# A change to a kernel

A Trainium2 kernel in Tile for eight cores. Each change is traced through the code before it is run; then its result is given, and at the end why.

## The reference

~~~python
import numpy as np
import jax
import jax.numpy as jnp
def _softmax(x, axis=-1):
    return jax.nn.softmax(x, axis=axis)
def _gelu(x):
    return jax.nn.gelu(x, approximate=True)
def _silu(x):
    return jax.nn.silu(x)
def _sigmoid(x):
    return jax.nn.sigmoid(x)
def _layernorm(x, axis=-1, eps=1e-05):
    m = jnp.mean(x, axis=axis, keepdims=True)
    v = jnp.var(x, axis=axis, keepdims=True)
    return (x - m) / jnp.sqrt(v + eps)
def _scatter_add(tgt, idx, src, axis=0):
    return tgt.at[idx].add(src)
def _segment_sum(src, seg, n):
    return jax.ops.segment_sum(src, seg, n)
kernel_name = 'mk_seq_preln_d1_jaxref_r8_412ad1'
def setup_float32(seed: int=0):
    np.random.seed(seed)
    _w = jnp.asarray
    def _L0_attn_setup():
        import jax, jax.numpy as jnp
        import numpy as np
        HIDDEN = 256
        N_HEADS = 16
        HEAD_DIM = HIDDEN // N_HEADS
        def rotate_half(x):
            x1, x2 = jnp.split(x, 2, axis=-1)
            return jnp.concatenate([-x2, x1], axis=-1)
        key = jax.random.key(0)
        k0, k1, k2, k3, k4 = jax.random.split(key, 5)
        B, S = (1, 256)
        scale = 1.0 / np.sqrt(HIDDEN)
        return {'hidden_states': jax.random.normal(k0, (B, S, HIDDEN), dtype=jnp.float32), 'Wq': jax.random.normal(k1, (HIDDEN, HIDDEN), dtype=jnp.float32) * scale, 'Wk': jax.random.normal(k2, (HIDDEN, HIDDEN), dtype=jnp.float32) * scale, 'Wv': jax.random.normal(k3, (HIDDEN, HIDDEN), dtype=jnp.float32) * scale, 'Wo': jax.random.normal(k4, (HIDDEN, HIDDEN), dtype=jnp.float32) * scale, 'gate': jnp.zeros((1, N_HEADS, 1, 1), dtype=jnp.float32)}
    _L0_attn_in = _L0_attn_setup()
    def _L0_ffn_setup():
        import jax, jax.numpy as jnp
        import numpy as np
        B, S, H, F, E, K = (2, 128, 256, 688, 8, 2)
        key = jax.random.key(0)
        k0, k1, k2, k3, k4 = jax.random.split(key, 5)
        x = jax.random.normal(k0, (B, S, H), dtype=jnp.float32)
        router_w = jax.random.normal(k1, (E, H), dtype=jnp.float32) * 0.02
        gate_w = jax.random.normal(k2, (E, F, H), dtype=jnp.float32) * 0.02
        up_w = jax.random.normal(k3, (E, F, H), dtype=jnp.float32) * 0.02
        down_w = jax.random.normal(k4, (E, H, F), dtype=jnp.float32) * 0.02
        return {'x': x, 'router_w': router_w, 'gate_w': gate_w, 'up_w': up_w, 'down_w': down_w}
    _L0_ffn_in = _L0_ffn_setup()
    _d = {'L0_attn_hidden_states': _L0_attn_in['hidden_states'], 'L0_attn_Wq': _L0_attn_in['Wq'], 'L0_attn_Wk': _L0_attn_in['Wk'], 'L0_attn_Wv': _L0_attn_in['Wv'], 'L0_attn_Wo': _L0_attn_in['Wo'], 'L0_attn_gate': _L0_attn_in['gate'], 'L0_ffn_router_w': _L0_ffn_in['router_w'], 'L0_ffn_gate_w': _L0_ffn_in['gate_w'], 'L0_ffn_up_w': _L0_ffn_in['up_w'], 'L0_ffn_down_w': _L0_ffn_in['down_w']}
    _x0 = _d['L0_attn_hidden_states']
    _d['L0_attn_hidden_states'] = jax.random.normal(jax.random.fold_in(jax.random.key(0), 1), (1, 1024, 256), dtype=_x0.dtype)
    del _x0
    return _d
def reference_float32(L0_attn_hidden_states, L0_attn_Wq, L0_attn_Wk, L0_attn_Wv, L0_attn_Wo, L0_attn_gate, L0_ffn_router_w, L0_ffn_gate_w, L0_ffn_up_w, L0_ffn_down_w):
    def _L0_attn_ref(hidden_states, Wq, Wk, Wv, Wo, gate):
        import jax, jax.numpy as jnp
        import numpy as np
        HIDDEN = 256
        N_HEADS = 16
        HEAD_DIM = HIDDEN // N_HEADS
        def rotate_half(x):
            x1, x2 = jnp.split(x, 2, axis=-1)
            return jnp.concatenate([-x2, x1], axis=-1)
        B, S, H = hidden_states.shape
        q = hidden_states @ Wq.T
        k = hidden_states @ Wk.T
        v = hidden_states @ Wv.T
        inv_freq = 1.0 / 10000.0 ** (jnp.arange(0, H, 2, dtype=jnp.float32) / H)
        t = jnp.arange(S, dtype=jnp.float32)
        freqs = t[:, None] * inv_freq[None, :]
        emb = jnp.concatenate([freqs, freqs], axis=-1)[None]
        cos, sin = (jnp.cos(emb), jnp.sin(emb))
        q = q * cos + rotate_half(q) * sin
        k = k * cos + rotate_half(k) * sin
        def split_heads(x):
            return x.reshape(B, S, N_HEADS, HEAD_DIM).transpose(0, 2, 1, 3)
        q, k, v = (split_heads(q), split_heads(k), split_heads(v))
        k_feat = jax.nn.elu(k) + 1.0
        memory = jnp.einsum('bhsd,bhse->bhde', k_feat, v)
        norm_term = k_feat.sum(axis=2)
        q_feat = jax.nn.elu(q) + 1.0
        mem_out = jnp.einsum('bhsd,bhde->bhse', q_feat, memory)
        denom = jnp.einsum('bhsd,bhd->bhs', q_feat, norm_term)[..., None]
        mem_out = mem_out / denom
        scale = 1.0 / jnp.sqrt(jnp.float32(HEAD_DIM))
        scores = jnp.einsum('bhqd,bhkd->bhqk', q, k) * scale
        attn = jnp.einsum('bhqk,bhkd->bhqd', jax.nn.softmax(scores, axis=-1), v)
        g = jax.nn.sigmoid(gate)
        combined = g * mem_out + (1.0 - g) * attn
        combined = combined.transpose(0, 2, 1, 3).reshape(B, S, H)
        return combined @ Wo.T
    def _L0_ffn_ref(x, router_w, gate_w, up_w, down_w):
        import jax, jax.numpy as jnp
        import numpy as np
        B, S, H, F, E, K = (2, 128, 256, 688, 8, 2)
        b, s, h = x.shape
        xf = x.reshape(-1, h)
        logits = xf @ router_w.T
        top_v, top_i = jax.lax.top_k(logits, K)
        probs = jax.nn.softmax(top_v.astype(jnp.float32), axis=-1).astype(logits.dtype)
        combine = jnp.sum(jax.nn.one_hot(top_i, E, dtype=x.dtype) * probs[..., None], axis=1)
        g = jnp.einsum('th,efh->etf', xf, gate_w)
        u = jnp.einsum('th,efh->etf', xf, up_w)
        y = jnp.einsum('etf,ehf->eth', jax.nn.silu(g) * u, down_w)
        out = jnp.einsum('te,eth->th', combine, y)
        return out.reshape(b, s, h)
    x = L0_attn_hidden_states
    x = x + _L0_attn_ref(_layernorm(x, axis=-1), L0_attn_Wq, L0_attn_Wk, L0_attn_Wv, L0_attn_Wo, L0_attn_gate)
    x = x + _L0_ffn_ref(_layernorm(x, axis=-1), L0_ffn_router_w, L0_ffn_gate_w, L0_ffn_up_w, L0_ffn_down_w)
    return x
_drawn_inputs = setup_float32
def setup_float32(seed=0):
    import zlib
    import numpy as np
    out = dict(_drawn_inputs(seed))
    spreads = {'L0_attn_gate': (0.0, 0.8)}
    factors = {'L0_ffn_router_w': 3.276,
     'L0_ffn_gate_w': 2.879,
     'L0_ffn_up_w': 2.855,
     'L0_ffn_down_w': 2.86}
    for name, (base, spread) in spreads.items():
        noise = np.random.default_rng([zlib.crc32(name.encode()), seed]).standard_normal(out[name].shape)
        drawn = base * np.exp(spread * noise) if base else spread * noise
        out[name] = jnp.asarray(drawn.astype(out[name].dtype))
    for name, factor in factors.items():
        out[name] = (out[name] * factor).astype(out[name].dtype)
    return out
def setup_inputs():
    return {k: jnp.asarray(v).astype(jnp.bfloat16) for k, v in setup_float32(0).items()}
def reference(**inputs):
    out = reference_float32(**{k: v.astype(jnp.float32) for k, v in inputs.items()})
    return jax.tree.map(lambda v: v.astype(jnp.bfloat16), out)
~~~

## The kernel

This version passes the check below. Parts that the changes do not touch are left out, as marked.

~~~python
import ml_dtypes
import numpy as np
import concourse.bass as bass
import concourse.tile as tile
from concourse import mybir
F32 = mybir.dt.float32
BF = mybir.dt.bfloat16
ALU = mybir.AluOpType
AF = mybir.ActivationFunctionType
CORES = ("core_a", "core_b", "hbm")
GROUPS = [list(range(8))]
S, H, NH, HD, E, FF = 1024, 256, 16, 16, 8, 688
T = 128
NCH = 6
CH = [128] * 5 + [48]
CAP = 64
GU = 112
BOUND = 4.0 * 78.0
def input_shard_spec():
    return {
        "L0_attn_hidden_states": (None, CORES, None),
        "L0_ffn_gate_w": (CORES, None, None),
        "L0_ffn_up_w": (CORES, None, None),
        "L0_ffn_down_w": (CORES, None, None),
    }
def _rope_table():
    inv = (1.0 / np.float32(10000.0) ** (np.arange(0, H, 2, dtype=np.float32) / np.float32(H))).astype(np.float32)
    t = np.arange(S, dtype=np.float32)
    fr = (t[:, None] * inv[None, :]).astype(np.float32).astype(np.float64)
    c, s = np.cos(fr).T, np.sin(fr).T
    tab = np.stack([c, -s, s], axis=1)
    tab = tab.reshape(128, 3, 8, T).transpose(2, 0, 1, 3)
    return np.ascontiguousarray(tab).astype(ml_dtypes.bfloat16)
def _const_table():
    p = np.arange(128)
    ident = np.eye(128)
    mask8 = (p[:, None] // HD == np.arange(8)[None, :]).astype(np.float64)
    mask4 = ((p[:, None] // HD) % 4 == np.arange(4)[None, :]).astype(np.float64)
    z = np.zeros((128, 4))
    return np.concatenate([ident, mask8, mask4, z], axis=1).astype(ml_dtypes.bfloat16)
def _slot_table():
    p = np.arange(128)
    tri = (p[:, None] < p[None, :]).astype(np.float64) - 256.0 * np.eye(128)
    iota = np.broadcast_to(np.arange(CAP) - 256.0, (128, CAP))
    return np.concatenate([tri, iota], axis=1).astype(ml_dtypes.bfloat16)
def kernel(tc: tile.TileContext, ins: dict, outs: list) -> None:
    nc = tc.nc
# ... lines 48 to 52 left out
    with tc.sbuf_pool(name="sb", bufs=1) as sp, tc.sbuf_pool(name="wk", bufs=2) as wk, tc.psum_pool(name="ps", bufs=1) as pp:
        def mtile(name, shape=(128, 512), dt=F32):
            return pp.tile(list(shape), dt, tag="m", bufs=4, name=name)
        gw, uw, dw = ins["L0_ffn_gate_w"], ins["L0_ffn_up_w"], ins["L0_ffn_down_w"]
        wn = {n: sp.tile([128, 2, H], BF, name=f"wn_{n}") for n in "qkvo"}
        xt = sp.tile([128, H], BF, name="xt")
        cst = sp.tile([128, 144], BF, name="cst")
        rope = sp.tile([128, 3, T], BF, name="rope")
        gate = sp.tile([128, NH], BF, name="gate")
        gn = sp.tile([128, NCH, H], BF, name="gn")
        un = sp.tile([128, NCH, H], BF, name="un")
        dn = sp.tile([128, 2, FF], BF, name="dn")
        rw_n = sp.tile([8, H], BF, name="rw_n")
        slot = sp.tile([128, 128 + CAP], BF, name="slot")
        def wload(eng, n):
            eng.dma_start(out=wn[n][:], in_=ins[f"L0_attn_W{n}"].rearrange("(a p) h -> p a h", p=128))
        nc.scalar.dma_start(out=cst[:], in_=cst_d[:])
        nc.sync.dma_start(out=xt[:], in_=x_d[0])
        wload(nc.sync, "k")
        wload(nc.scalar, "q")
        wload(nc.scalar, "v")
        nc.scalar.dma_start(out=gate[:], in_=ins["L0_attn_gate"].rearrange("a h b c -> a (h b c)").to_broadcast([128, NH]))
        pid = nc.sync.partition_id()
        nc.sync.dma_start(out=rope[:], in_=rope_d[bass.ds(pid, 1)].rearrange("a p c t -> (a p) c t"))
# ... lines 77 to 82 left out
        def late_loads():
            nc.vector.memset(wn["o"][:, 0, 0:1], 0.0)
            for t_, d_ in ((gn, gw), (un, uw)):
                nc.sync.dma_start(out=t_[0:48, 5], in_=d_[0, 640:688])
            wload(nc.sync, "o")
            nc.sync.dma_start(out=rw_n[:], in_=ins["L0_ffn_router_w"][:, :])
            nc.sync.dma_start(out=slot[:], in_=slot_d[:])
        ident = cst[:, 0:128]
        mask8 = cst[:, 128:136]
        zz = sp.tile([128, 512], BF, name="zz")
        nc.vector.memset(zz[:], 0.0)
        mask = sp.tile([128, 4, T], BF, name="mask")
        tab = sp.tile([128, 4], F32, name="tab")
        nc.vector.memset(tab[:, 0:2], 0.0)
        nc.vector.memset(tab[:, 2:3], -0.5)
        nc.scalar.activation(out=tab[:, 1:2], in_=tab[:, 0:1], func=AF.Exp)
        va = sp.tile([128, NH, 17], BF, name="va")
        nc.vector.memset(va[:, :, 16:17], 1.0)
        kt_all = [sp.tile([128, 8, T], BF, name=f"kt_all{j}") for j in range(2)]
        va_all = sp.tile([128, 8, NH * 17], BF, name="va_all")
        mb_all = sp.tile([128, 8, 38], BF, name="mb_all")
        pw = [4 * CH[c] + H for c in range(NCH - 1)] + [2 * GU + H]
        w_all = [sp.tile([128, 8, pw[c]], BF, name=f"w_all{c}") for c in range(NCH)]
        o_all = sp.tile([128, 8, H], BF, name="o_all")
        shared = [t[:] for t in kt_all + [va_all, mb_all] + w_all + [o_all]]
        def stats(src, tag, between=None):
            st = wk.tile([128, 6], F32, name=f"st{tag}")
            mv = wk.tile([128, 2], F32, name=f"mv{tag}")
            ve = wk.tile([128, 1], F32, name=f"ve{tag}")
            r = sp.tile([128, 1], F32, name=f"r{tag}")
            nc.vector.bn_stats(out=st[:], in_=src)
            nc.vector.bn_aggr(out=mv[:], in_=st[:])
            nc.vector.tensor_scalar(out=ve[:], in0=mv[:, 1:2], scalar1=1e-5, scalar2=None, op0=ALU.add)
            nc.gpsimd.tensor_tensor(out=r[:], in0=ve[:], in1=tab[:, 2:3], op=ALU.pow)
            return mv, r
        with tc.collective(replica_groups=GROUPS, shared_outs=shared, sems=11) as cc:
            sem_i = [0]
            def gather(dst, src):
                s = cc.sems[sem_i[0]]
                sem_i[0] += 1
                inc = cc.remote_dma_broadcast_einops(dst[:], src, remote_sem=s, repeat="R p f -> S p R f")
                cc.wait_inc(s, inc, acquire=[dst[:]])
            order = tc.manual_schedule(engines={mybir.EngineType.PE, mybir.EngineType.Activation, mybir.EngineType.DVE, mybir.EngineType.Pool})
            order.__enter__()
            xn = sp.tile([128, H], BF, name="xn")
            wbox = [mtile("wps")[:, 0:512]]
            def warm(n, cols=512):
                for _ in range(n):
                    nc.tensor.matmul(wbox[0][:, 0:cols], lhsT=zz[:, 0:128], rhs=zz[:, 0:cols], start=True, stop=True)
            mv1, r1 = stats(xt[:], "a")
            nc.vector.tensor_copy(mask[:], cst[:, 136:140].unsqueeze(2).to_broadcast([128, 4, T]))
            nc.vector.tensor_scalar(out=xn[:], in0=xt[:], scalar1=mv1[:, 0:1], scalar2=r1[:], op0=ALU.subtract, op1=ALU.mult)
            warm(6)
            wT = {}
            def wtrans(n, eng):
                ps = mtile(f"wt_{n}", (128, 1024), BF)
                for a in range(2):
                    for k in range(2):
                        nc.tensor.transpose(ps[:, k * 256 + a * 128 : k * 256 + a * 128 + 128], wn[n][:, a, k * 128 : (k + 1) * 128], ident)
                t = sp.tile([128, 2, H], BF, name=f"wT_{n}")
                nc.scalar.copy(t[:].rearrange("p k o -> p (k o)"), ps[:, 0:512])
                wT[n] = t
            wtrans("k", nc.scalar)
            wtrans("q", nc.scalar)
            gc = sp.tile([128, NH], F32, name="gc")
            ge = sp.tile([128, NH], F32, name="ge")
            nc.vector.tensor_scalar(out=gc[:], in0=gate[:], scalar1=-80.0, scalar2=None, op0=ALU.max)
            nc.scalar.activation(out=ge[:], in_=gc[:], func=AF.Exp, scale=-1.0)
            xp = mtile("xp", (128, 1024), BF)
            for k in range(2):
                nc.tensor.transpose(xp[:, k * 128 : (k + 1) * 128], xn[:, k * 128 : (k + 1) * 128], ident)
            xT = sp.tile([128, 2, T], BF, name="xT")
            nc.vector.tensor_copy(xT[:].rearrange("p k t -> p (k t)"), xp[:, 0:256])
            wtrans("v", nc.scalar)
            def proj(n):
                ps = mtile(f"pr_{n}")
                for j in range(2):
                    for k in range(2):
                        nc.tensor.matmul(ps[:, j * 128 : (j + 1) * 128], lhsT=wT[n][:, k, j * 128 : (j + 1) * 128], rhs=xT[:, k, :], start=(k == 0), stop=(k == 1))
                return ps[:, 0:256].rearrange("p (j t) -> p j t", j=2)
            rot = {n: sp.tile([128, 2, T], BF, name=f"rot{n}") for n in "kq"}
            def rotary(ps, n, j):
                t1 = wk.tile([128, T], BF, name=f"rt1{n}")
                t2 = wk.tile([128, T], BF, name=f"rt2{n}")
                nc.vector.tensor_tensor(out=t1[:], in0=ps[:, j], in1=rope[:, 0], op=ALU.mult)
                nc.vector.tensor_tensor(out=t2[:], in0=ps[:, 1 - j], in1=rope[:, 1 + j], op=ALU.mult)
                nc.vector.tensor_tensor(out=rot[n][:, j], in0=t1[:], in1=t2[:], op=ALU.add)
            qd = [sp.tile([128, 4, T], BF, name=f"qd{j}") for j in range(2)]
            def qmask(j):
                nc.vector.tensor_tensor(out=qd[j][:], in0=rot["q"][:, j : j + 1].to_broadcast([128, 4, T]), in1=mask[:], op=ALU.mult)
            kT, qT = rot["k"], rot["q"]
            def elu_pre(src, n):
                m = wk.tile([128, 2, T], BF, name=f"em{n}")
                f = wk.tile([128, 2, T], BF, name=f"ef{n}")
                nc.vector.tensor_scalar(out=m[:], in0=src[:], scalar1=0.0, scalar2=None, op0=ALU.min)
                nc.vector.tensor_scalar(out=f[:], in0=src[:], scalar1=0.0, scalar2=None, op0=ALU.max)
                return m, f
            def elu_exp(m, n):
                ex = wk.tile([128, 2, T], BF, name=f"ee{n}")
                nc.scalar.activation(out=ex[:], in_=m[:], func=AF.Exp)
                return ex
            def elu_add(f, ex, n):
                o = sp.tile([128, 2, T], BF, name=f"elu{n}")
                nc.vector.tensor_tensor(out=o[:], in0=f[:], in1=ex[:], op=ALU.add)
                return o
# ... lines 188 to 197 left out
            qsb = sp.tile([128, 2, T], BF, name="qsb")
            nc.scalar.copy(qsb[:].rearrange("p j t -> p (j t)"), qps.rearrange("p j t -> p (j t)"))
            ksb = sp.tile([128, 2, T], BF, name="ksb")
            nc.scalar.copy(ksb[:].rearrange("p j t -> p (j t)"), kps.rearrange("p j t -> p (j t)"))
            def piece_ops(c, act=False):
                f = CH[c]
                box = {}
                def first():
                    box["ps"] = mtile(f"wp{c}", (128, 1024), BF)
                def tr(i, k):
                    if not box:
                        first()
                    t_ = (gn, un)[i]
                    if f == 128:
                        lo = (2 * i + k) * f
                    else:
                        lo = k * GU + 64 * i
                    nc.tensor.transpose(box["ps"][:, lo : lo + f], t_[0:f, c, k * 128 : (k + 1) * 128], ident[0:f, 0:f])
                def trd(a):
                    lo = pw[c] - H + a * 128
                    nc.tensor.transpose(box["ps"][0:f, lo : lo + 128], dn[:, a, c * 128 : c * 128 + f], ident)
                def fin():
                    ps = box["ps"]
                    t = sp.tile([128, pw[c]], BF, name=f"wpc{c}")
                    if act:
                        nc.scalar.copy(t[:], ps[:, 0 : pw[c]])
                    elif f == 128:
                        nc.vector.tensor_copy(t[:], ps[:, 0 : pw[c]])
                    else:
                        nc.vector.memset(t[:], 0.0)
                        for k in range(2):
                            nc.vector.tensor_copy(t[:, k * GU : k * GU + 48], ps[:, k * GU : k * GU + 48])
                            nc.vector.tensor_copy(t[:, k * GU + 64 : (k + 1) * GU], ps[:, k * GU + 64 : (k + 1) * GU])
                        nc.vector.tensor_copy(t[0:f, 2 * GU :], ps[0:f, 2 * GU :][:, 0:H])
                    gather(w_all[c], t[:])
                ops = [(lambda i=i, k=k: tr(i, k)) for i in range(2) for k in range(2)] + [lambda: trd(0)]
                ops.append(lambda: (trd(1), fin()))
                return ops
            def attend_s(n):
                r, j = n % 8, n // 8
                sc = pp.tile([128, 1024], F32, tag="sc", bufs=2, name="sc")
                for a in range(2):
                    nc.tensor.matmul(sc[:, a * 512 : (a + 1) * 512], lhsT=kt_all[j][a * 64 : a * 64 + 64, r, :], rhs=qd[j][a * 64 : a * 64 + 64].rearrange("p i t -> p (i t)"), start=True, stop=True)
                return sc
            def attend_pv(n, p):
                r, j = n % 8, n // 8
                for i in range(8):
                    h = 8 * j + i
                    nc.tensor.matmul(pv[:, h * 17 : (h + 1) * 17], lhsT=p[:, i, :], rhs=va_all[:, r, h * 17 : (h + 1) * 17], start=(n == 0 and i == 0), stop=(r == 7), skip_group_check=True)
            def lin_a():
                kfp = mtile("kfp", (128, 1024), BF)
                for j in range(2):
                    nc.tensor.transpose(kfp[:, j * 128 : (j + 1) * 128], feats["k"][:, j], ident)
                nc.vector.tensor_copy(kft[:], kfp[:, 0:256])
            def lin_b():
                mps = mtile("mps")
                for j in range(2):
                    nc.tensor.matmul(mps[:, j * 136 : (j + 1) * 136], lhsT=kft[:, j * 128 : (j + 1) * 128], rhs=va[:, 8 * j : 8 * j + 8, :].rearrange("p h d -> p (h d)"), start=True, stop=True)
                mbt = wk.tile([128, 2, 8, 17], F32, name="mbt", bufs=1)
                for j in range(2):
                    nc.vector.tensor_tensor(
                        out=mbt[:, j],
                        in0=mps[:, j * 136 : (j + 1) * 136].rearrange("p (h d) -> p h d", h=8),
                        in1=mask8.unsqueeze(2).to_broadcast([128, 8, 17]),
                        op=ALU.mult,
                    )
                with nc.allow_low_precision("one term of each sum is not zero"):
                    nc.vector.tensor_reduce(out=mbc[:, 0:34].rearrange("p (j d) -> p j d", j=2), in_=mbt[:].rearrange("p j h d -> p j d h"), op=ALU.add, axis=mybir.AxisListType.X)
                gather(mb_all, mbc[:])
            def lin_c():
                ms = wk.tile([128, 2, 17], F32, name="ms", bufs=1)
                nc.vector.tensor_reduce(out=ms[:].rearrange("p j d -> p (j d)"), in_=mb_all[:, :, 0:34].rearrange("p r f -> p f r"), op=ALU.add, axis=mybir.AxisListType.X)
                for j in range(2):
                    nc.vector.tensor_tensor(out=mbx[:, j], in0=ms[:, j : j + 1].to_broadcast([128, 8, 17]), in1=mask8.unsqueeze(2).to_broadcast([128, 8, 17]), op=ALU.mult)
            def lin_d():
                mo = mtile("mo")
                for j in range(2):
                    nc.tensor.matmul(mo[:, j * 136 : (j + 1) * 136], lhsT=feats["q"][:, j], rhs=mbx[:, j].rearrange("p h d -> p (h d)"), start=True, stop=True)
                bound_b(mo)
                mo3 = mo[:, 0:272].rearrange("p (h d) -> p h d", h=NH)
                rm = wk.tile([128, NH], F32, name="rm", bufs=1)
                ra = wk.tile([128, NH], F32, name="ra", bufs=1)
                nc.vector.reciprocal(rm[:].unsqueeze(2), mo3[:, :, 16:17])
                nc.vector.tensor_tensor(out=ra[:], in0=rm[:], in1=gs[:], op=ALU.mult)
                nc.vector.tensor_tensor(out=am[:], in0=mo3[:, :, 0:16], in1=ra[:].unsqueeze(2).to_broadcast([128, NH, 16]), op=ALU.mult)
                nc.vector.tensor_reduce(out=bound[:], in_=mo[0:1, 288:304], op=ALU.max, axis=mybir.AxisListType.X)
            def lin_e():
                ps = mtile("ctm", (128, 1024), BF)
                for j in range(2):
                    nc.tensor.transpose(ps[:, j * 128 : (j + 1) * 128], am[:].rearrange("p h d -> p (h d)")[:, j * 128 : (j + 1) * 128], ident)
                nc.vector.tensor_copy(cTm[:].rearrange("p j t -> p (j t)"), ps[:, 0:256])
            def k_abs():
                nc.vector.tensor_reduce(out=mbc[:, 34:38].bitcast(F32), in_=kT[:], op=ALU.max, axis=mybir.AxisListType.X, apply_absolute_value=True)
            def q_abs():
                nc.vector.tensor_reduce(out=qab[:], in_=qT[:], op=ALU.max, axis=mybir.AxisListType.X, apply_absolute_value=True)
            def bound_a():
                nc.vector.tensor_reduce(out=gk[:], in_=mb_all[:, :, 34:38].bitcast(F32).rearrange("p r j -> p j r"), op=ALU.max, axis=mybir.AxisListType.X)
                nc.vector.tensor_tensor(out=kq[:], in0=gk[:], in1=qab[:], op=ALU.mult)
            def bound_b(mo):
                for j in range(2):
                    nc.tensor.matmul(mo[0:1, 288 + 8 * j : 296 + 8 * j], lhsT=kq[:, j : j + 1], rhs=mask8, start=True, stop=True)
            def x1_start(x1, d):
                late[f"x1{d}"] = x1
                nc.tensor.matmul(x1[:, 0:256], lhsT=ident, rhs=xt[:], start=True, stop=False)
                for j in range(2):
                    nc.tensor.matmul(x1[:, 0:256], lhsT=cTm[:, j], rhs=wT["o"][:, j, :], start=False, stop=False)
            def lin_f():
                x1_start(mtile("x10"), 0)
            def gate_math():
                nc.vector.tensor_scalar(out=gp[:], in0=ge[:], scalar1=1.0, scalar2=None, op0=ALU.add)
                nc.vector.reciprocal(gs[:], gp[:])
                nc.vector.tensor_tensor(out=og[:], in0=ge[:], in1=gs[:], op=ALU.mult)
                ogm = wk.tile([128, 2, 8], F32, name="ogm", bufs=1)
                nc.vector.tensor_tensor(out=ogm[:], in0=og[:].rearrange("p (j h) -> p j h", j=2), in1=mask8.unsqueeze(1).to_broadcast([128, 2, 8]), op=ALU.mult)
                nc.vector.tensor_reduce(out=ogf[:], in_=ogm[:], op=ALU.add, axis=mybir.AxisListType.X)
            def comb_a(j):
                pv3 = pv[:, 0:272].rearrange("p (h d) -> p h d", h=NH)[:, 8 * j : 8 * j + 8]
                rp = wk.tile([128, 8], F32, name="rp")
                nc.vector.reciprocal(rp[:].unsqueeze(2), pv3[:, :, 16:17])
                nc.vector.tensor_tensor(out=ap_[j][:], in0=pv3[:, :, 0:16], in1=rp[:].unsqueeze(2).to_broadcast([128, 8, 16]), op=ALU.mult)
            def comb_b(j):
                ps = mtile("ctp", (128, 1024), BF)
                nc.tensor.transpose(ps[:, 0:128], ap_[j][:].rearrange("p h d -> p (h d)"), ident)
                nc.vector.tensor_copy(cTp[j][:], ps[:, 0:128])
            def comb_c(j):
                for d in (0,):
                    nc.tensor.matmul(late[f"x1{d}"][:, 0:256], lhsT=cTp[j][:], rhs=wog[:, j, :], start=False, stop=(j == 1))
            gp = sp.tile([128, NH], F32, name="gp")
            gs = sp.tile([128, NH], F32, name="gs")
            og = sp.tile([128, NH], F32, name="og")
            ogf = sp.tile([128, 2], F32, name="ogf")
            mbc = sp.tile([128, 38], BF, name="mbc")
            qab = sp.tile([128, 2], F32, name="qab")
            gk = sp.tile([128, 2], F32, name="gk")
            kq = sp.tile([128, 2], BF, name="kq")
            bound = sp.tile([1, 1], F32, name="bound")
            kft = sp.tile([128, 256], BF, name="kft")
            mbx = sp.tile([128, 2, 8, 17], BF, name="mbx")
            am = sp.tile([128, NH, 16], BF, name="am")
            cTm = sp.tile([128, 2, T], BF, name="cTm")
            ap_ = [sp.tile([128, 8, 16], BF, name=f"ap{j}") for j in range(2)]
            cTp = [sp.tile([128, T], BF, name=f"cTp{j}") for j in range(2)]
            wog = sp.tile([128, 2, H], BF, name="wog")
            late = {}
            feats = {}
            rwc = sp.tile([8, H], BF, name="rwc")
            def center():
                st = wk.tile([8, 6], F32, name="strw", bufs=1)
                mv = wk.tile([8, 2], F32, name="mvrw", bufs=1)
                nc.vector.bn_stats(out=st[:], in_=rw_n[:])
                nc.vector.bn_aggr(out=mv[:], in_=st[:])
                nc.vector.tensor_scalar(out=rwc[:], in0=rw_n[:], scalar1=mv[:, 0:1], scalar2=None, op0=ALU.subtract)
            def wo_ops():
                box = {}
                def tr(a, k):
                    if not box:
                        box["ps"] = mtile("wt_o", (128, 1024), BF)
                    nc.tensor.transpose(box["ps"][:, k * 256 + a * 128 : k * 256 + a * 128 + 128], wn["o"][:, a, k * 128 : (k + 1) * 128], ident)
                def rt():
                    for k in range(2):
                        nc.tensor.transpose(box["ps"][:, 512 + k * 8 : 512 + (k + 1) * 8], rwc[:, k * 128 : (k + 1) * 128], ident[0:8, 0:8])
                    t = sp.tile([128, 528], BF, name="wT_o")
                    nc.vector.tensor_copy(t[:], box["ps"][:, 0:528])
                    wT["o"] = t[:, 0:512].rearrange("p (k o) -> p k o", k=2)
                    wT["r"] = t[:, 512:528].rearrange("p (k e) -> p k e", k=2)
                    for j in range(2):
                        nc.vector.tensor_scalar(out=wog[:, j], in0=wT["o"][:, j], scalar1=ogf[:, j : j + 1], scalar2=None, op0=ALU.mult)
                return [(lambda a=a, k=k: tr(a, k)) for a in range(2) for k in range(2)] + [rt]
            pv = mtile("pv")
            warm(3)
            for op in piece_ops(0, True):
                op()
            rotary(qps, "q", 0)
            qmask(0)
            rotary(ksb, "k", 1)
            gather(kt_all[1], kT[:, 1])
            km, kfl = elu_pre(kT, "k")
            gate_math()
            warm(3)
            scs = {0: attend_s(0), 1: attend_s(1)}
            def q_second():
                rotary(qsb, "q", 1)
                qmask(1)
            def q_feat():
                late["qm"] = elu_pre(qT, "q")
            p1, p2, p3, p4, p5 = (piece_ops(c) for c in range(1, NCH))
            wo = wo_ops()
            plan = [
                [lin_a, k_abs, center] + p1[4:5],
                [lin_b] + p1[5:] + p2[:2],
                p2[2:5],
                p2[5:] + [q_second] + p3[:2],
                p3[2:5] + [q_feat, q_abs],
                p3[5:] + p4[:2],
                p4[2:5],
                p4[5:] + wo[:2],
                [lambda: comb_a(0)] + wo[2:5],
                [lin_c] + p5[:2] + [lambda: comb_b(0)],
                p5[2:4] + [bound_a],
                [lin_d],
                p5[4:6],
                [lin_e],
                [lin_f],
                [lambda: comb_c(0)],
            ]
            for n in range(16):
                p = wk.tile([128, 8, T], BF, name="p", bufs=3)
                nc.scalar.activation(out=p[:].rearrange("p h t -> p (h t)"), in_=scs.pop(n)[:], func=AF.Exp, scale=0.25)
# ... lines 406 to 409 left out
                if n == 0:
                    ke = elu_exp(km, "k")
                    feats["k"] = elu_add(kfl, ke, "k")
                    for op in p1[:4]:
                        op()
                if n + 2 < 16:
# ... lines 416 to 424 left out
            wbox[0] = pp.tile([128, 1024], F32, tag="sc", bufs=2, name="wps2")[:, 0:512]
# ... lines 426 to 431 left out
            x1b = sp.tile([128, H], BF, name="x1b")
            nc.scalar.copy(x1b[:], x1[:, 0:256])
            acc = sp.tile([128, H], F32, name="acc")
# ... lines 435 to 438 left out
            for k in range(2):
                nc.tensor.transpose(xp2[:, k * 128 : (k + 1) * 128], x1b[:, k * 128 : (k + 1) * 128], ident)
            x1T = sp.tile([128, 2, T], BF, name="x1T")
            nc.vector.tensor_copy(x1T[:].rearrange("p k t -> p (k t)"), xp2[:, 0:256])
# ... lines 443 to 447 left out
            mx = wk.tile([128, 8], F32, name="mx")
            nc.vector.max(out=mx[:], in_=lg[:, 0:8])
            sel = sp.tile([128, 8], BF, name="sel")
            nc.vector.tensor_scalar(out=sel[:], in0=lg[:, 0:8], scalar1=mx[:, 1:2], scalar2=None, op0=ALU.is_ge)
            ps_ = mtile("pos")
            nc.tensor.matmul(ps_[:, 0:8], lhsT=slot[:, 0:128], rhs=sel[:], start=True, stop=True)
            nc.tensor.matmul(ps_[0:1, 8:16], lhsT=va[:, 0, 16:17], rhs=sel[:], start=True, stop=True)
            lgs = sp.tile([128, 8], F32, name="lgs")
            nc.vector.tensor_copy(lgs[:], lg[:, 0:8])
            xn2 = sp.tile([128, H], BF, name="xn2")
            nc.vector.tensor_scalar(out=xn2[:], in0=x1b[:], scalar1=mv2[:, 0:1], scalar2=r2[:], op0=ALU.subtract, op1=ALU.mult)
            warm(3, 256)
            oh = sp.tile([128, E, CAP], BF, name="oh")
            xg_ps = [mtile(f"xg_ps{hf}") for hf in range(2)]
            xg = [sp.tile([128, 2, 4, CAP], BF, name=f"xg{hf}") for hf in range(2)]
            for hf in range(2):
                es = slice(4 * hf, 4 * hf + 4)
                nc.vector.tensor_tensor(out=oh[:, es], in0=slot[:, 128 : 128 + CAP].unsqueeze(1).to_broadcast([128, 4, CAP]), in1=ps_[:, 4 * hf : 4 + 4 * hf].unsqueeze(2).to_broadcast([128, 4, CAP]), op=ALU.is_equal)
            for hf in range(2):
                es = slice(4 * hf, 4 * hf + 4)
                for k in range(2):
                    nc.tensor.matmul(xg_ps[hf][:, k * 256 : (k + 1) * 256], lhsT=xn2[:, k * 128 : (k + 1) * 128], rhs=oh[:, es].rearrange("p e s -> p (e s)"), start=True, stop=True)
                if hf == 0:
                    nc.scalar.copy(xg[hf][:].rearrange("p k e s -> p (k e s)"), xg_ps[hf][:])
                else:
                    nc.vector.tensor_copy(xg[hf][:].rearrange("p k e s -> p (k e s)"), xg_ps[hf][:])
            def weights():
                nbr = wk.tile([128, 1], F32, name="nbr")
                nb = wk.tile([128, 1], F32, name="nb")
                nc.vector.tensor_scalar(out=nb[:], in0=mx[:, 0:1], scalar1=mx[:, 1:2], scalar2=-0.5, op0=ALU.add, op1=ALU.mult)
                nc.vector.tensor_tensor(out=nbr[:], in0=nb[:], in1=r2[:], op=ALU.mult)
                th = wk.tile([128, 8], F32, name="th")
                nc.scalar.activation(out=th[:], in_=lgs[:], func=AF.Tanh, bias=nbr[:], scale=r2[:])
                t5 = wk.tile([128, 8], F32, name="t5")
                nc.vector.tensor_scalar(out=t5[:], in0=th[:], scalar1=0.5, scalar2=0.5, op0=ALU.mult, op1=ALU.add)
                nc.vector.tensor_tensor(out=cw[:], in0=sel[:], in1=t5[:], op=ALU.mult)
            def flags():
                cm = wk.tile([1, 1], F32, name="cm", bufs=1)
                f1 = wk.tile([1, 1], F32, name="f1", bufs=1)
                f2 = wk.tile([1, 1], F32, name="f2", bufs=1)
                nc.vector.tensor_reduce(out=cm[:], in_=ps_[0:1, 8:16], op=ALU.max, axis=mybir.AxisListType.X)
                nc.vector.tensor_scalar(out=f1[:], in0=cm[:], scalar1=CAP + 0.5, scalar2=None, op0=ALU.is_gt)
                nc.vector.tensor_scalar(out=f2[:], in0=bound[:], scalar1=BOUND, scalar2=None, op0=ALU.is_gt)
                nc.vector.tensor_tensor(out=flag[:], in0=f1[:], in1=f2[:], op=ALU.max)
            flag = sp.tile([1, 1], mybir.dt.int32, name="flag")
            def weights_oh():
                nc.vector.tensor_tensor(out=ohc[:], in0=oh[:], in1=cw[:].unsqueeze(2).to_broadcast([128, E, CAP]), op=ALU.mult)
            def weights_T():
                ps = lgT[:]
                for i in range(4):
                    nc.tensor.transpose(ps[:, i * 128 : (i + 1) * 128], ohc[:, 2 * i : 2 * i + 2].rearrange("p e s -> p (e s)"), ident)
                nc.scalar.copy(ohT[:].rearrange("p i t -> p (i t)"), ps[:, 0:512])
            cw = sp.tile([128, 8], F32, name="cw")
            ohc = sp.tile([128, E, CAP], BF, name="ohc")
            ohT = sp.tile([128, 4, T], BF, name="ohT")
            y = [pp.tile([128, 4, H], F32, tag="sc", bufs=2, name=f"y{i}") for i in range(2)]
            hh = {}
            def gate_up(c):
# ... lines 506 to 513 left out
                sg = wk.tile([128, 512], BF, name="sg", bufs=3)
                nc.scalar.activation(out=sg[0:f], in_=g[0:f], func=AF.Silu)
                hh[c] = wk.tile([128, E, CAP], BF, name="hh", bufs=3)
                nc.vector.tensor_tensor(out=hh[c][0:f].rearrange("p e t -> p (e t)"), in0=sg[0:f], in1=u[0:f], op=ALU.mult)
            def down(c, es=range(E)):
                f = CH[c]
                for e in es:
                    lo = (e % 2) * CAP
                    nc.tensor.matmul(y[e // 4][lo : lo + CAP, (e // 2) % 2], lhsT=hh[c][0:f, e, :], rhs=w_all[c][0:f, e, pw[c] - H :], start=(c == 0 and e % 4 < 2), stop=(c == NCH - 1), skip_group_check=True)
            def last_gate_up():
                c = NCH - 1
                sg = wk.tile([128, 512], BF, name="sg", bufs=3)
                hh[c] = wk.tile([128, E, CAP], BF, name="hh", bufs=3)
                for hf in range(2):
                    gu = mtile("gu")
                    for e in range(4):
                        for k in range(2):
                            nc.tensor.matmul(gu[0:GU, e * CAP : (e + 1) * CAP], lhsT=w_all[c][:, 4 * hf + e, k * GU : (k + 1) * GU], rhs=xg[hf][:, k, e, :], start=(k == 0), stop=(k == 1))
                    cols = slice(hf * 256, (hf + 1) * 256)
                    nc.scalar.activation(out=sg[0:48, cols], in_=gu[0:48, 0:256], func=AF.Silu)
                    nc.vector.tensor_tensor(out=hh[c][0:48, 4 * hf : 4 * hf + 4].rearrange("p e t -> p (e t)"), in0=sg[0:48, cols], in1=gu[64:GU, 0:256], op=ALU.mult)
# ... lines 535 to 548 left out
            ysb = [sp.tile([128, 2, H], BF, name=f"ysb{i}") for i in range(2)]
# ... lines 550 to 556 left out
            ob = sp.tile([128, H], BF, name="ob")
            def careful():
                aps = wk.tile([128, NH, 16], BF, name="c_ap", bufs=1)
                for h in range(NH):
                    j, a, i = h // 8, (h % 8) // 4, h % 4
                    sc = pp.tile([128, 1024], F32, tag="sc", bufs=2, name="c_sc")
                    for b in range(2):
                        nc.tensor.matmul(sc[:, b * 512 : (b + 1) * 512], lhsT=qd[j][a * 64 : a * 64 + 64, i], rhs=kt_all[j][a * 64 : a * 64 + 64, 4 * b : 4 * b + 4].rearrange("p r t -> p (r t)"), start=True, stop=True)
                    sm = wk.tile([128, 1], F32, name="c_sm")
                    nm = wk.tile([128, 1], F32, name="c_nm")
                    nc.vector.tensor_reduce(out=sm[:], in_=sc[:], op=ALU.max, axis=mybir.AxisListType.X)
                    nc.vector.tensor_scalar(out=nm[:], in0=sm[:], scalar1=-0.25, scalar2=None, op0=ALU.mult)
                    pr = wk.tile([128, 1024], BF, name="c_p")
# ... lines 570 to 573 left out
                    pts = wk.tile([128, 1024], BF, name="c_pts")
# ... lines 575 to 578 left out
                    rp = wk.tile([128, 1], F32, name="c_rp")
# ... lines 580 to 585 left out
                for j in range(2):
                    ps = mtile("c_ct", (128, 1024), BF)
                    nc.tensor.transpose(ps[:, 0:128], aps[:, 8 * j : 8 * j + 8].rearrange("p h d -> p (h d)"), ident)
                    ct = wk.tile([128, T], BF, name="c_cts")
                    nc.vector.tensor_copy(ct[:], ps[:, 0:128])
                    nc.tensor.matmul(x1s[:, 0:256], lhsT=ct[:], rhs=wog[:, j, :], start=False, stop=(j == 1))
                cacc = wk.tile([128, H], F32, name="c_acc", bufs=1)
                nc.vector.tensor_copy(cacc[:], x1s[:, 0:256])
                st = wk.tile([128, 6], F32, name="c_st", bufs=1)
                mv = wk.tile([128, 2], F32, name="c_mv", bufs=1)
                ve = wk.tile([128, 1], F32, name="c_ve", bufs=1)
                rs = wk.tile([128, 1], F32, name="c_rs", bufs=1)
# ... lines 598 to 601 left out
                cx = wk.tile([128, H], BF, name="c_xn", bufs=1)
# ... lines 603 to 606 left out
                cxT = wk.tile([128, 2, T], BF, name="c_xT", bufs=1)
# ... lines 608 to 611 left out
                cls = wk.tile([128, 8], F32, name="c_lgs", bufs=1)
                cmx = wk.tile([128, 8], F32, name="c_mx", bufs=1)
                cnb = wk.tile([128, 1], F32, name="c_nb", bufs=1)
                cth = wk.tile([128, 8], F32, name="c_th", bufs=1)
                ccw = wk.tile([128, 8], F32, name="c_cw", bufs=1)
# ... lines 617 to 622 left out
                for q4 in range(2):
                    cy = pp.tile([128, 4, H], F32, tag="sc", bufs=2, name="c_y")
                    for c in range(NCH):
# ... lines 626 to 632 left out
                        sg = wk.tile([128, 512], BF, name="c_sg")
                        nc.scalar.activation(out=sg[0:f], in_=gu[0][0:f], func=AF.Silu)
                        ch = wk.tile([128, 4, T], BF, name="c_h")
# ... lines 636 to 651 left out
~~~

## The check

Each version is built for the chip and then run in the instruction-level simulator with its race detector on. The run must end, and the outputs must be finite and agree with the reference within bounds. A version can fail by a data race, a semaphore race, a deadlock, NaN or inf, wrong values, a read of memory that it has not written, or a refusal by the build. The simulator fills memory that was never written with NaN and refuses most reads of bytes that still belong to an earlier tile. Tile gives a tile its slot at its first write; tiles of one tag take their slots in the order in which the code first writes them, while other ready work may be reordered; a deadlock over slots is found when the kernel is built.

## Change 1, to the kernel above

~~~diff
--- before.py
+++ after.py
@@ -36,8 +36,7 @@
     ident = np.eye(128)
     mask8 = (p[:, None] // HD == np.arange(8)[None, :]).astype(np.float64)
     mask4 = ((p[:, None] // HD) % 4 == np.arange(4)[None, :]).astype(np.float64)
-    z = np.zeros((128, 4))
-    return np.concatenate([ident, mask8, mask4, z], axis=1).astype(ml_dtypes.bfloat16)
+    return np.concatenate([ident, mask8, np.zeros((128, 8)), mask8, mask4, np.zeros((128, 4))], axis=1).astype(ml_dtypes.bfloat16)
 def _slot_table():
     p = np.arange(128)
     tri = (p[:, None] < p[None, :]).astype(np.float64) - 256.0 * np.eye(128)
@@ -56,7 +55,7 @@
         gw, uw, dw = ins["L0_ffn_gate_w"], ins["L0_ffn_up_w"], ins["L0_ffn_down_w"]
         wn = {n: sp.tile([128, 2, H], BF, name=f"wn_{n}") for n in "qkvo"}
         xt = sp.tile([128, H], BF, name="xt")
-        cst = sp.tile([128, 144], BF, name="cst")
+        cst = sp.tile([128, 160], BF, name="cst")
         rope = sp.tile([128, 3, T], BF, name="rope")
         gate = sp.tile([128, NH], BF, name="gate")
         gn = sp.tile([128, NCH, H], BF, name="gn")
@@ -100,7 +99,7 @@
         nc.vector.memset(va[:, :, 16:17], 1.0)
         kt_all = [sp.tile([128, 8, T], BF, name=f"kt_all{j}") for j in range(2)]
         va_all = sp.tile([128, 8, NH * 17], BF, name="va_all")
-        mb_all = sp.tile([128, 8, 38], BF, name="mb_all")
+        mb_all = sp.tile([128, 8, 36], BF, name="mb_all")
         pw = [4 * CH[c] + H for c in range(NCH - 1)] + [2 * GU + H]
         w_all = [sp.tile([128, 8, pw[c]], BF, name=f"w_all{c}") for c in range(NCH)]
         o_all = sp.tile([128, 8, H], BF, name="o_all")
@@ -130,7 +129,7 @@
                 for _ in range(n):
                     nc.tensor.matmul(wbox[0][:, 0:cols], lhsT=zz[:, 0:128], rhs=zz[:, 0:cols], start=True, stop=True)
             mv1, r1 = stats(xt[:], "a")
-            nc.vector.tensor_copy(mask[:], cst[:, 136:140].unsqueeze(2).to_broadcast([128, 4, T]))
+            nc.vector.tensor_copy(mask[:], cst[:, 152:156].unsqueeze(2).to_broadcast([128, 4, T]))
             nc.vector.tensor_scalar(out=xn[:], in0=xt[:], scalar1=mv1[:, 0:1], scalar2=r1[:], op0=ALU.subtract, op1=ALU.mult)
             warm(6)
             wT = {}
@@ -253,6 +252,7 @@
                 mps = mtile("mps")
                 for j in range(2):
                     nc.tensor.matmul(mps[:, j * 136 : (j + 1) * 136], lhsT=kft[:, j * 128 : (j + 1) * 128], rhs=va[:, 8 * j : 8 * j + 8, :].rearrange("p h d -> p (h d)"), start=True, stop=True)
+                norms(mps, ksq, mbc[0:16, 34:36].bitcast(F32))
                 mbt = wk.tile([128, 2, 8, 17], F32, name="mbt", bufs=1)
                 for j in range(2):
                     nc.vector.tensor_tensor(
@@ -273,29 +273,30 @@
                 mo = mtile("mo")
                 for j in range(2):
                     nc.tensor.matmul(mo[:, j * 136 : (j + 1) * 136], lhsT=feats["q"][:, j], rhs=mbx[:, j].rearrange("p h d -> p (h d)"), start=True, stop=True)
-                bound_b(mo)
+                norms(mo, qsq, qn[:])
                 mo3 = mo[:, 0:272].rearrange("p (h d) -> p h d", h=NH)
                 rm = wk.tile([128, NH], F32, name="rm", bufs=1)
                 ra = wk.tile([128, NH], F32, name="ra", bufs=1)
                 nc.vector.reciprocal(rm[:].unsqueeze(2), mo3[:, :, 16:17])
                 nc.vector.tensor_tensor(out=ra[:], in0=rm[:], in1=gs[:], op=ALU.mult)
                 nc.vector.tensor_tensor(out=am[:], in0=mo3[:, :, 0:16], in1=ra[:].unsqueeze(2).to_broadcast([128, NH, 16]), op=ALU.mult)
-                nc.vector.tensor_reduce(out=bound[:], in_=mo[0:1, 288:304], op=ALU.max, axis=mybir.AxisListType.X)
             def lin_e():
                 ps = mtile("ctm", (128, 1024), BF)
                 for j in range(2):
                     nc.tensor.transpose(ps[:, j * 128 : (j + 1) * 128], am[:].rearrange("p h d -> p (h d)")[:, j * 128 : (j + 1) * 128], ident)
                 nc.vector.tensor_copy(cTm[:].rearrange("p j t -> p (j t)"), ps[:, 0:256])
-            def k_abs():
-                nc.vector.tensor_reduce(out=mbc[:, 34:38].bitcast(F32), in_=kT[:], op=ALU.max, axis=mybir.AxisListType.X, apply_absolute_value=True)
-            def q_abs():
-                nc.vector.tensor_reduce(out=qab[:], in_=qT[:], op=ALU.max, axis=mybir.AxisListType.X, apply_absolute_value=True)
-            def bound_a():
-                nc.vector.tensor_reduce(out=gk[:], in_=mb_all[:, :, 34:38].bitcast(F32).rearrange("p r j -> p j r"), op=ALU.max, axis=mybir.AxisListType.X)
-                nc.vector.tensor_tensor(out=kq[:], in0=gk[:], in1=qab[:], op=ALU.mult)
-            def bound_b(mo):
-                for j in range(2):
-                    nc.tensor.matmul(mo[0:1, 288 + 8 * j : 296 + 8 * j], lhsT=kq[:, j : j + 1], rhs=mask8, start=True, stop=True)
+            def k_sq():
+                nc.vector.tensor_tensor(out=ksq[:], in0=kT[:], in1=kT[:], op=ALU.mult)
+            def q_sq():
+                nc.vector.tensor_tensor(out=qsq[:], in0=qT[:], in1=qT[:], op=ALU.mult)
+            def norms(ps, sq, out):
+                for j in range(2):
+                    nc.tensor.matmul(ps[0:16, 272:400], lhsT=cst[:, 128 + 8 * j : 144 + 8 * j], rhs=sq[:, j], start=(j == 0), stop=(j == 1))
+                nc.vector.tensor_reduce(out=out, in_=ps[0:16, 272:400], op=ALU.max, axis=mybir.AxisListType.X)
+            def bound():
+                nc.vector.tensor_reduce(out=gk[:], in_=mb_all[0:16, :, 34:36].bitcast(F32).rearrange("p r j -> p j r"), op=ALU.max, axis=mybir.AxisListType.X)
+                nc.vector.tensor_tensor(out=kq[:], in0=gk[:], in1=qn[:], op=ALU.mult)
+                nc.vector.tensor_scalar(out=over[:], in0=kq[:], scalar1=BOUND * BOUND, scalar2=None, op0=ALU.is_gt)
             def x1_start(x1, d):
                 late[f"x1{d}"] = x1
                 nc.tensor.matmul(x1[:, 0:256], lhsT=ident, rhs=xt[:], start=True, stop=False)
@@ -326,11 +327,14 @@
             gs = sp.tile([128, NH], F32, name="gs")
             og = sp.tile([128, NH], F32, name="og")
             ogf = sp.tile([128, 2], F32, name="ogf")
-            mbc = sp.tile([128, 38], BF, name="mbc")
-            qab = sp.tile([128, 2], F32, name="qab")
-            gk = sp.tile([128, 2], F32, name="gk")
-            kq = sp.tile([128, 2], BF, name="kq")
-            bound = sp.tile([1, 1], F32, name="bound")
+            mbc = sp.tile([128, 36], BF, name="mbc")
+            nc.vector.memset(mbc[:, 34:36], 0.0)
+            ksq = sp.tile([128, 2, T], BF, name="ksq")
+            qsq = sp.tile([128, 2, T], BF, name="qsq")
+            qn = sp.tile([16, 1], F32, name="qn")
+            gk = sp.tile([16, 1], F32, name="gk")
+            kq = sp.tile([16, 1], F32, name="kq")
+            over = sp.tile([16, 1], BF, name="over")
             kft = sp.tile([128, 256], BF, name="kft")
             mbx = sp.tile([128, 2, 8, 17], BF, name="mbx")
             am = sp.tile([128, NH, 16], BF, name="am")
@@ -383,20 +387,20 @@
             p1, p2, p3, p4, p5 = (piece_ops(c) for c in range(1, NCH))
             wo = wo_ops()
             plan = [
-                [lin_a, k_abs, center] + p1[4:5],
+                [lin_a, k_sq, center] + p1[4:5],
                 [lin_b] + p1[5:] + p2[:2],
                 p2[2:5],
                 p2[5:] + [q_second] + p3[:2],
-                p3[2:5] + [q_feat, q_abs],
+                p3[2:5] + [q_feat, q_sq],
                 p3[5:] + p4[:2],
                 p4[2:5],
                 p4[5:] + wo[:2],
                 [lambda: comb_a(0)] + wo[2:5],
                 [lin_c] + p5[:2] + [lambda: comb_b(0)],
-                p5[2:4] + [bound_a],
+                p5[2:4],
                 [lin_d],
                 p5[4:6],
-                [lin_e],
+                [lin_e, bound],
                 [lin_f],
                 [lambda: comb_c(0)],
             ]
@@ -452,6 +456,7 @@
             ps_ = mtile("pos")
             nc.tensor.matmul(ps_[:, 0:8], lhsT=slot[:, 0:128], rhs=sel[:], start=True, stop=True)
             nc.tensor.matmul(ps_[0:1, 8:16], lhsT=va[:, 0, 16:17], rhs=sel[:], start=True, stop=True)
+            nc.tensor.matmul(ps_[0:1, 16:17], lhsT=va[0:16, 0, 16:17], rhs=over[:], start=True, stop=True)
             lgs = sp.tile([128, 8], F32, name="lgs")
             nc.vector.tensor_copy(lgs[:], lg[:, 0:8])
             xn2 = sp.tile([128, H], BF, name="xn2")
@@ -487,7 +492,7 @@
                 f2 = wk.tile([1, 1], F32, name="f2", bufs=1)
                 nc.vector.tensor_reduce(out=cm[:], in_=ps_[0:1, 8:16], op=ALU.max, axis=mybir.AxisListType.X)
                 nc.vector.tensor_scalar(out=f1[:], in0=cm[:], scalar1=CAP + 0.5, scalar2=None, op0=ALU.is_gt)
-                nc.vector.tensor_scalar(out=f2[:], in0=bound[:], scalar1=BOUND, scalar2=None, op0=ALU.is_gt)
+                nc.vector.tensor_scalar(out=f2[:], in0=ps_[0:1, 16:17], scalar1=0.5, scalar2=None, op0=ALU.is_gt)
                 nc.vector.tensor_tensor(out=flag[:], in0=f1[:], in1=f2[:], op=ALU.max)
             flag = sp.tile([1, 1], mybir.dt.int32, name="flag")
             def weights_oh():
~~~

### Trace

1. The diff, hunk by hunk.
   - `_const_table`: columns become ident, mask8, 8 zeros, mask8, mask4, 4 zeros.
   - `cst` goes from 144 to 160 columns. `mb_all` goes from `[128, 8, 38]` to `[128, 8, 36]`.
   - `mask` reads `cst[:, 152:156]`.
   - `lin_b` gains `norms(mps, ksq, ...)` in a PSUM tile of tag "m".
   - `lin_d` swaps `bound_b(mo)` for `norms(mo, qsq, qn[:])` and loses the reduce of `mo[0:1, 288:304]`.
   - `k_abs`, `q_abs`, `bound_a`, `bound_b` become `k_sq`, `q_sq`, `norms`, `bound`.
   - `mbc` shrinks to 36 columns with a memset of 34:36. New tiles are `ksq`, `qsq`, `qn`, `over`; `gk` and `kq` become `[16, 1]` F32.
   - `plan`: `k_sq` and `q_sq` take the old places, and `bound` moves to entry 13.
   - A matmul writes `ps_[0:1, 16:17]`, and `flags` reads it.

2. Constant columns. The widths 128+8+8+8+4+4 sum to 160, equal to the new `cst`. mask8 is at 128:136, zeros at 136:144, mask8 again at 144:152, mask4 at 152:156. `mask8 = cst[:, 128:136]` still holds and `mask` takes mask4. The declaration of `cst_d` is left out, so its width is not judged. The new indices agree with the table.

3. Stationary operand of `norms`. For j=0 it is `cst[:, 128:144]`: mask8, then zeros. For j=1 it is `cst[:, 136:152]`: zeros, then mask8. Output row h<8 therefore sums the 16 squares of head h from `sq[:, 0]` and adds zero from j=1; row 8+h gets the reverse. K=128, M=16, N=128, both operands bf16. Output rows equal heads 0 to 15.

4. Does the `start` in `norms` damage the products already in `mps`? Columns 0:136 and 136:272 were each finished with `start=True, stop=True`. The norm group takes 272:400, bytes 1088 to 1600 of a 2048-byte bank. By the Trainium skill's PSUM page, `first_mm` clears bits over the bank and written quadrant, here quadrant 0, but leaves the data. Nothing adds to 0:272 afterwards. The j=0 matmul sets the bits of 272:400 and j=1 adds there. The same holds in `mo`, whose two products also finish first. The sums and their neighbours survive.

5. Is every element that the reduce reads written? It reads `ps[0:16, 272:400]`, exactly the matmul output: 16 rows by 128 tokens. The output is `[16, 1]` F32, either `qn` or `mbc[0:16, 34:36].bitcast(F32)`. The latter starts at byte 68, a multiple of 4. A max into F32 raises no low-precision matter. PE to DVE on this tile is ordered by the tracked tile dependency and bank. Nothing unwritten is read.

6. Bytes sent from `mbc`. Columns 0:34 come from the reduce in `lin_b` on all partitions. Columns 34:36 come from the memset on all partitions, then are overwritten on 0:16. The memset is traced before the plan runs, so the reduce follows it in DVE order, with the overlap on one tile tracked. `gather(mb_all, mbc[:])` follows both. Without the memset, partitions 16:128 would be sent unwritten; the line `nc.vector.memset(mbc[:, 34:36], 0.0)` supplies them. Nothing printed writes `mbc` after the gather.

7. Receiving side. Each rank's row is 36 bf16, 72 bytes. Rank r's norm word sits at 72r+68: 68 for r=0, 284 for r=3, 572 for r=7, all multiples of 4. The bitcast view `[16, 8, 1]`, rearranged, is `[16, 1, 8]` and reduces to `gk` `[16, 1]`. Source and destination agree at 36. The number of `gather` calls is unchanged, so the 11 semaphores are numbered as before. `lin_c` still reads only 0:34. The acquire covers all of `mb_all`, and `bound` at entry 13 comes after `lin_c` at entry 9.

8. Are `ksq` and `qsq` ready? `k_sq` is in entry 0 and `lin_b` in entry 1. `rotary(ksb, "k", 1)` precedes the plan; rotation of k's first half is in left-out lines, though `elu_pre(kT, "k")` already reads both halves before the plan. `q_sq` is in entry 4 after `q_second` in entry 3, and `lin_d` is entry 11. Closures find `ksq`, `qsq` and `qn`, since the assignments run before any plan entry. Both inputs of each square are the same tile from partition 0, so no quadrant mismatch arises.

9. Could the manual order close a cycle? In `lin_b` PE waits for DVE's `ksq`, issued in entry 0. DVE's norm reduce then waits for PE matmuls already issued. In `lin_d` DVE waits for PE, which waits for `mbx` from entry 9 and `qsq` from entry 4. `bound` waits for `qn` from entry 11. Every edge points backward in program order. The number of tag "m" tiles is unchanged, and of those the change touches no tile lives into a later phase except `ps_`, which `flags` already read at 8:16.

10. The new matmul on `ps_`. `lhsT=va[0:16, 0, 16:17]` is `[16, 1]` of ones from the early memset; `over` is `[16, 1]` bf16, written on DVE by `bound`. Output is one element at column 16. Its `start=True` clears quadrant 0 bits, but columns 0:8 and 8:16 are complete groups whose data stay. Might K=16 beside K=128 be a row-tile collision? The warned case is different row tiles running together in one mode; this operand starts at row 0, inside the rows the K=128 matmul occupies, so they are not disjoint tiles. PE completes matmuls in program order by the skill's TensorE page. No concurrent writer appears.

11. The arithmetic of the flag. The score is q·k with scale 0.25. Cauchy's inequality gives (q·k)² ≤ |q|²|k|², so comparing the product of maxima with `BOUND * BOUND` = 312² = 97344 is the right form. Layernormed input with weights of scale 1/16 gives entries of order 1 and squared norms of order 16, with maxima of some tens. The product is a few thousand, far below the limit. `over` is 0, its sum 0, and `0 > 0.5` is false. bf16 rounding of squares cannot bridge that gap. If the flag rose anyway, `careful` (partly left out) would compute the same attention.

12. Leftover names. `flags` no longer reads the tile `bound`; the name is now a function used in `plan`. The printed lines hold no remaining use of `qab`, `k_abs`, `q_abs`, `bound_a` or `bound_b`. Growth is about 1 KiB for the two squares plus small tiles, against dominant gathered buffers of roughly 82 KiB, so a space sum is not needed.

13. Weighing. No fault is found. The riskiest new access is the transmission and bitcast read of `mbc` columns 34:36, where only 16 partitions get norms; the memset of 34:36 closes it for never-written bytes, and 72-byte rows close alignment. The second risk is `start` clearing inside shared banks, closed by the earlier groups being finished. The forecast is a pass, with residual doubt only for left-out lines and builder checks.

Verdict before the run: it passes the check (chance of passing: 88 in 100).

### Result

The version produced NaN or inf.

~~~text
concourse.bass_interp.WorkerFailure: Worker process crashed during simulation: 1 (exit code 1), 6 (exit code 1)
Worker 1 raised bass_rust.NonfiniteError: mbc_245 has 1 nan elements, 0.021701388888888888%
(The other workers' errors are in this exception's `raised`, and on stderr.)
~~~

## Trying a fix

Worker 1 reports one NaN in `mbc_245`; 0.021701388888888888% of 128 x 36 = 4608 elements is exactly 1. Worker 6 also exited, its own error unprinted. The memset makes partitions 16:128 zero, so unwritten bytes are not the source. `norms(mps, ksq, mbc[0:16, 34:36].bitcast(F32))` stores an F32 maximum of sums, whose low 16 bits land in column 34. `gather(mb_all, mbc[:])` reads that half as bf16, and when its eight exponent bits are all ones with a nonzero mantissa it is a NaN. The removed `k_abs` stored single bf16 magnitudes as F32, whose low halves are zero. A repair that leaves `gather(mb_all, mbc[:])` reading BF must make every half sent a finite bf16. Rounding the maximum into one bf16 column does so at the source; the reader must drop its bitcast too. No other printed F32 value travels through a bf16 tile.

~~~diff
--- before.py
+++ after.py
@@ -253,5 +253,6 @@
                 for j in range(2):
                     nc.tensor.matmul(mps[:, j * 136 : (j + 1) * 136], lhsT=kft[:, j * 128 : (j + 1) * 128], rhs=va[:, 8 * j : 8 * j + 8, :].rearrange("p h d -> p (h d)"), start=True, stop=True)
-                norms(mps, ksq, mbc[0:16, 34:36].bitcast(F32))
+                norms(mps, ksq, kn[:])
+                nc.vector.tensor_copy(mbc[0:16, 34:35], kn[:])
                 mbt = wk.tile([128, 2, 8, 17], F32, name="mbt", bufs=1)
                 for j in range(2):
@@ -295,5 +296,5 @@
                 nc.vector.tensor_reduce(out=out, in_=ps[0:16, 272:400], op=ALU.max, axis=mybir.AxisListType.X)
             def bound():
-                nc.vector.tensor_reduce(out=gk[:], in_=mb_all[0:16, :, 34:36].bitcast(F32).rearrange("p r j -> p j r"), op=ALU.max, axis=mybir.AxisListType.X)
+                nc.vector.tensor_reduce(out=gk[:], in_=mb_all[0:16, :, 34:35].rearrange("p r j -> p j r"), op=ALU.max, axis=mybir.AxisListType.X)
                 nc.vector.tensor_tensor(out=kq[:], in0=gk[:], in1=qn[:], op=ALU.mult)
                 nc.vector.tensor_scalar(out=over[:], in0=kq[:], scalar1=BOUND * BOUND, scalar2=None, op0=ALU.is_gt)
@@ -332,4 +333,5 @@
             ksq = sp.tile([128, 2, T], BF, name="ksq")
             qsq = sp.tile([128, 2, T], BF, name="qsq")
+            kn = sp.tile([16, 1], F32, name="kn")
             qn = sp.tile([16, 1], F32, name="qn")
             gk = sp.tile([16, 1], F32, name="gk")
~~~

Column 34 becomes a rounded finite bf16 on partitions 0:16 and column 35 keeps the memset's zero, so no half can be a NaN. The message keeps 36 columns and its semaphore. Rounding moves the squared norm by at most about one part in 512, small beside the limit's distance from overflow. `kn` adds 4 bytes per partition. What remains is a fault in `lin_d`, `bound` or the one-column matmul that the early stop hid; none is visible. Chance of passing: 90 in 100.

The patched version passed the check.

The run confirms that rounding the key norm to bf16 in column 34 removes the NaN; it was not run on a chip. This removes what the checker objects to, by changing the values sent. The norm gives up F32 precision, and DVE gains a copy. The try's "one part in 512" is too small: bf16 has 8 significant bits, so rounding to nearest moves a value by up to about one part in 256, still little here, since it shifts a score of 78 by about 0.15. "No other printed F32 value travels through a bf16 tile" is true only of raw bits: `x1b` takes rounded F32 sums. `kn` holds 4 bytes per partition, but its slot is padded to 32. The message does not say which half was the NaN.

## Why change 1 failed

The checker tests the operand that a gather such as this one reads, in the dtype of the view through which it is read. `gather(mb_all, mbc[:])` reads `mbc` as BF with no bitcast, so both halves of an F32 word stored there by bitcast must be finite bf16 values. The message names `mbc`, and its percentage counts bf16 elements. Before the change, only widened bf16 values were stored there.

On a chip the failing version's gather moves the same bytes from BF to BF, `bound` reads them back as F32, and `lin_c` reads only 0:34, so only the checker objects (not run).

The trace in hindsight. Step 5 stopped short: "The latter starts at byte 68, a multiple of 4. A max into F32 raises no low-precision matter." It tested alignment and never asked what the two halves mean as bf16, the dtype in which the gather reads `mbc[:]`. Step 7 repeated this, settling the bitcast by alignment alone, and step 13 called that closed.

The kernel before the change also used a bitcast, `mbc[:, 34:38].bitcast(F32)`, so the form of the line was no warning; the source of the values was. The printed `sq` operands and the reduce of `[0:16, 272:400]` show before any run that F32 sums had taken the place of single bf16 magnitudes.

Step 12's "roughly 82 KiB" is also off: the gathered buffers take 69120 + 4096 + 4352 + 576 + 4096 = 82240 bytes, about 80.3 KiB. This does not affect the verdict.

To carry over. When a change stores new F32 values through a bitcast into a BF tile, and an instruction or a DMA reads them through a BF view, check whether their low halves can form a bf16 NaN or inf; values widened from bf16 cannot, but accumulated F32 sums can.
